# A change to a kernel

A Trainium2 kernel in raw Bass. Each change is traced through the code before it is run; then its result is given, and at the end why.

## The inputs

The reference program's inputs, by name, type and shape:

~~~text
x: float32 [12500, 64]
src: int32 [200000]
dst: int32 [200000]
edge_attr_64: float32 [200000, 64]
edge_type_8: int32 [200000]
edge_weight: float32 [200000]
node_type_4: int32 [12500]
L0_gnn_W1: float32 [64, 64]
L0_gnn_b1: float32 [64]
L0_gnn_W2: float32 [64, 64]
L0_gnn_b2: float32 [64]
L1_gnn_W1: float32 [64, 128]
L1_gnn_b1: float32 [128]
L1_gnn_W2: float32 [128, 64]
L1_gnn_b2: float32 [64]
L2_gnn_W0: float32 [64, 64]
L2_gnn_att0: float32 [1, 128]
L2_gnn_beta0: float32 [1]
L2_gnn_b0: float32 [64]
L2_gnn_W1: float32 [64, 64]
L2_gnn_att1: float32 [1, 128]
L2_gnn_beta1: float32 [1]
L2_gnn_b1: float32 [64]
L2_gnn_rW1: float32 [64, 64]
L2_gnn_rb1: float32 [64]
L2_gnn_rW2: float32 [64, 64]
L2_gnn_rb2: float32 [64]
L3_gnn_k_lin: float32 [4, 64, 64]
L3_gnn_q_lin: float32 [4, 64, 64]
L3_gnn_v_lin: float32 [4, 64, 64]
L3_gnn_a_lin: float32 [4, 64, 64]
L3_gnn_rel_att: float32 [8, 64, 64]
L3_gnn_rel_msg: float32 [8, 64, 64]
L3_gnn_rel_pri: float32 [8]
L3_gnn_skip: float32 [4]
~~~

## The kernel

This version passes the check below. Parts that the changes do not touch are left out, as marked.

~~~python
from contextlib import ExitStack
import concourse.bass as bass
from concourse import mybir
ALU = mybir.AluOpType
ACT = mybir.ActivationFunctionType
AX = mybir.AxisListType
F32 = mybir.dt.float32
BF16 = mybir.dt.bfloat16
I16 = mybir.dt.int16
I32 = mybir.dt.int32
U32 = mybir.dt.uint32
P = 128
C = 4
GE = P * C
# ... lines 15 to 21 stand in the diff
ND = -(-(N + P) // P) * P
# ... lines 23 to 29 stand in the diff
CHUNKS = N // CH
BIG = 2.0 ** 99
LN_EPS = 1e-5
SM_EPS = 1e-16
COS_EPS2 = 1e-16
SLOPE = 0.2
def build(nc, io, out):
    with ExitStack() as ctx:
# ... lines 38 to 49 left out
        def dram(name, shape, dt=F32):
            return nc.dram_tensor(name, shape, dt).ap()
        x1_d, x2_d, x3_d, h1_d, h2_d = (dram(f"{n}_d", (N, F)) for n in ("x1", "x2", "x3", "h1", "h2"))
        src_d = dram("src_d", (GROUPS + 1, P, C), I32)
        rel_d = dram("rel_d", (GROUPS + 1, P, C), I32)
# ... lines 55 to 61 stand in the diff
        stat_d = dram("stat_d", (ND, 3 * 4), BF16)
        stash_d = dram("stash_d", (GROUPS + 1, P, C * (F + 2)))
        reltab_d = dram("reltab_d", (NR * N, 2 * F))
        trash_d = dram("trash_d", (P, C * (F + 2)))
        acc = sb("acc", [P, ND])
        top = sb("top", [P, ND])
        iota16 = sb("iota16", [P, ND], I16)
# ... lines 69 to 72 left out
        ident = sb("ident", [P, P])
        work = sb("work", [P, 5440])
        rows = [sb(f"rows{k}", [P, C, 2 * F]) for k in range(RING)]
        pay = [sb(f"pay{k}", [P, C, F + 1]) for k in range(RING)]
        dwin = [sb(f"dwin{k}", [P, 3 * (F + 2)], BF16) for k in range(RING)]
        idx = [sb(f"idx{k}", [P, C], I32) for k in range(RING)]
        small = sb("small", [P, 256])
        wts = sb("wts", [P, 2400])
        bias = sb("bias", [P, 640])
        bank = [ctx.enter_context(nc.psum_tensor(f"bank{b}", [P, 512], F32)) for b in range(8)]
        onehot = [work[:, k * 512:(k + 1) * 512].rearrange("p (c n) -> p c n", c=C) for k in range(RING)]
        turned = [work[:, 2048 + k * 256:2048 + (k + 1) * 256].bitcast(BF16) for k in range(RING)]
        block_ = [work[:, 3072 + k * 256:3072 + (k + 1) * 256].bitcast(BF16) for k in range(RING)]
# ... lines 86 to 106 left out
        loaded, made, stored, sched = (sem(n) for n in ("loaded", "made", "prep_stored", "sched_stored"))
# ... lines 108 to 111 left out
        QP = GROUPS // 4
        spans = top[0:QP, 8192:8192 + 2048].bitcast(I32).rearrange("p (g e) -> p g e", g=4)
        spansf = acc[0:QP, 10240:10240 + 2048].rearrange("p (g e) -> p g e", g=4)
        lo, hi, nwin = small[0:QP, 0:4], small[0:QP, 4:8], small[0:QP, 8:12]
# ... lines 116 to 122 stand in the diff
        ones = small[:, 40:41]
        prod64 = work[0:64, 3072:3136]
        sg = wts[:, wcols["skip"][0]:wcols["beta"][1]]
        rel_made, windows_made, counts_made, total_made = (sem(n) for n in ("rel_made", "windows_made", "counts_made", "total_made"))
        with nc.Block() as block:
            loads = []
            @block.sync
            def _(sp):
                def load(dst, src):
                    loads.append(1)
                    sp.dma_start(dst, src).then_inc(loaded, 16)
# ... lines 134 to 171 left out
                sp.dma_start(src_d[0:GROUPS].rearrange("g p c -> p g c"), raw_i[1].rearrange("p (g c) -> p g c", c=C)).then_inc(stored, 16)
                sp.dma_start(rel_d[0:GROUPS].rearrange("g p c -> p g c"), raw_i[2].rearrange("p (g c) -> p g c", c=C)).then_inc(stored, 16)
                sp.wait_ge(pooled, 2)
                sp.dma_start(iota_d.rearrange("(p a) b -> p (a b)", p=P), iota_i).then_inc(stored, 16)
                for d in (src_d, rel_d):
                    sp.dma_start(d[GROUPS], zero_i[:, 0:C]).then_inc(stored, 16)
                sp.dma_start(sched_d.rearrange("(p a) b -> p a b", p=P), idle).then_inc(stored, 16)
                sp.dma_start(dsttab_d[N:ND, :].rearrange("(p a) b -> p a b", p=(ND - N) // 2), dpad[0:(ND - N) // 2, :, :]).then_inc(stored, 16)
                sp.dma_start(stat_d[N:ND, :].rearrange("(p a) b -> p a b", p=(ND - N) // 2), dpad[0:(ND - N) // 2, :, 0:12]).then_inc(stored, 16)
                sp.wait_ge(windows_made, 1)
                sp.dma_start(base_d.rearrange("(p a) b -> p (a b)", p=QP), lo_i).then_inc(stored, 16)
                sp.dma_start(nwin_d.rearrange("(p a) b -> p (a b)", p=QP), hi_i).then_inc(stored, 16)
                sp.wait_ge(total_made, 1)
                sp.dma_start(iters_d, total_i).then_inc(stored, 16)
                sp.wait_ge(stored, 16 * 11)
# ... lines 187 to 194 stand in the diff
                nc.gpsimd.iota(iota16[:], pattern=[[1, ND]], base=0, channel_multiplier=0)
                nc.gpsimd.memset(ident[:], 0.0)
                nc.gpsimd.iota(iota_i, pattern=[[1, ND // P]], base=0, channel_multiplier=ND // P).then_inc(pooled, 1)
                pool.wait_ge(pooled, 2)
# ... lines 199 to 201 left out
            def _(dve):
                V = nc.vector
                add, mul = ALU.add, ALU.mult
                chained = [0]
                def link(ins):
                    chained[0] += 1
                    ins.then_inc(made, 1)
                    dve.wait_ge(made, chained[0])
                def show(ins, signal):
                    ins.then_inc(signal, 1)
                    dve.wait_ge(signal, 1)
# ... lines 213 to 229 left out
                link(V.tensor_tensor(hi, hi, lo, ALU.subtract))
                link(V.tensor_scalar(hi, hi, float(P), None, add))
                link(V.tensor_copy(hi_i, hi))
                link(V.tensor_scalar(hi_i, hi_i, 7, None, ALU.arith_shift_right))
# ... lines 234 to 243 stand in the diff
                    for h in range(2):
                        link(V.tensor_tensor(prod64, wts[0:64, g:g + 64], att[:, 64 * h:64 * h + 64], mul))
                        link(V.tensor_reduce(wts[0:64, a + h:a + h + 1], prod64, AX.X, add))
                    link(V.memset(wts[64:65, g + 64:g + 65], 1.0))
# ... lines 248 to 260 left out
            def _(pe):
                pe.wait_ge(counts_made, 1)
                pe.matmul(bank[0][0:1, 0:1], nsum, ones[0:QP, :], start=True, stop=True).then_inc(summed, 1)
            @block.scalar
            def _(act):
                act.wait_ge(loaded, 16 * len(loads))
                nc.scalar.activation(sg, sg, ACT.Exp, scale=-1.0).then_inc(acted, 1)
        with nc.Block() as block:
            @block.sync
            def _(sp):
                steps_n = sp.value_load(iters_d[0:1, 1:2], min_val=GROUPS, max_val=GROUPS * WIN)
# ... lines 272 to 280 stand in the diff
                    with sp.Fori(0, GROUPS) as g:
                        first = sp.value_load(base_d[bass.ds(g, 1), :], min_val=0, max_val=N - 1)
                        count = sp.value_load(nwin_d[bass.ds(g, 1), :], min_val=1, max_val=WIN)
                        with sp.Fori(0, count) as w:
# ... lines 285 to 295 stand in the diff
        def sweep(tag, kind, table=None, index_d=None):
            expand = kind in ("gat", "mix", "hgt")
            online = kind in ("gat", "hgt")
            R = {"sum": F, "sum_attr": 2 * F, "gat": 2, "mix": F + 1, "hgt": F + 1}[kind]
            width = {"sum": F, "sum_attr": F, "gat": F + 2, "mix": F + 2, "hgt": 2 * F}[kind]
            dw = 4 if kind == "mix" else F + 2
            L = dict(onehot=0, turned=0, turn_copied=0, blocked=0, expanded=0,
# ... lines 303 to 305 left out
            if kind in ("sum", "sum_attr"):
                L = dict(onehot=0, summed_=0, added=1)
            if kind == "mix":
                L = dict(onehot=0, turned=0, turn_copied=0, expanded=0, below=1, cos_part=1, gate_kept=1, shifted=1, exped=1,
                         gat_part=2, fused=2, weighed=2, gated=2, paid=3, summed_=3, added=4)
            S = {n: psem(f"{tag}_{n}") for n in L}
            s_idx = [psem(f"{tag}_idx{k}") for k in range(RING)]
            s_rows = [psem(f"{tag}_rows{k}") for k in range(RING)]
            s_dwin = [psem(f"{tag}_dwin{k}") for k in range(RING)] if expand else None
            s_attr = [psem(f"{tag}_attr{k}") for k in range(RING)] if kind == "sum_attr" else None
            s_stash = [psem(f"{tag}_stash{k}") for k in range(RING)] if kind == "gat" else None
            pool_cleared, dve_cleared = psem(f"{tag}_pool_cleared"), psem(f"{tag}_dve_cleared")
            last_rows = "scored" if kind == "gat" else "paid" if kind in ("mix", "hgt") else "summed_"
            by_target = stat_d if kind == "mix" else dsttab_d
            def rowv(k):
                if kind in ("sum", "sum_attr"):
                    return rows[k][:, :, 0:F]
                flat = rows[k][:].rearrange("p c f -> p (c f)")
                return flat[:, 0:C * width].rearrange("p (c f) -> p c f", c=C)
            turn_b, exp_b, sum_b = bank[0:2], bank[2:4], bank[6:8]
# ... lines 326 to 331 stand in the diff
                        eng.sem_inc(S[n], PRIME)
# ... lines 333 to 340 stand in the diff
                    grp[-b] = eng.snap(old_grp[b], min_val=0, max_val=GROUPS)
                return off, grp
# ... lines 343 to 354 stand in the diff
                _, old_off, old_grp = carried[eng.engine.name]
                for b in range(1, lag_off + 1):
                    eng.reg_mov(old_off[b], OFF_IDLE)
                for b in range(1, lag_grp + 1):
# ... lines 359 to 363 left out
            def _(sp):
                sp.wait_ge(pool_cleared, 1)
                sp.wait_ge(dve_cleared, 1)
                for k in range(RING):
                    if expand:
                        sp.dma_start(dwin[k][:, 0:3 * dw], by_target[0:P, :]).then_inc(s_dwin[k], 16)
                    if kind == "mix":
                        sp.dma_start(rowv(k), stash_d[k].rearrange("p (c f) -> p c f", c=C)).then_inc(s_rows[k], 16)
                    if kind == "gat":
                        sp.wait_ge(s_rows[k], 16)
                        sp.dma_start(stash_d[GROUPS].rearrange("p (c f) -> p c f", c=C), rowv(k)).then_inc(s_stash[k], 16)
                        sp.wait_ge(s_stash[k], 16)
                for k in range(RING):
                    if expand:
                        sp.wait_ge(s_dwin[k], 16)
                    if kind == "mix":
                        sp.wait_ge(s_rows[k], 16)
                n = rounds(sp)
                attr_reg = sp.alloc_register(f"{tag}_attr_at") if kind == "sum_attr" else None
                lag_g = 3 if kind == "gat" else 0
# ... lines 384 to 419 stand in the diff
                if online:
                    nc.gpsimd.memset(top[0:R, :], -BIG)
                if expand:
                    for k in range(RING):
# ... lines 424 to 427 left out
                nc.gpsimd.memset(small[:], 0.0).then_inc(pool_cleared, 1)
                if kind == "mix":
                    return
                pool.wait_ge(pool_cleared, 1)
                pool.wait_ge(dve_cleared, 1)
                for k in range(RING):
# ... lines 434 to 455 stand in the diff
                pe.wait_ge(pool_cleared, 1)
# ... lines 457 to 518 stand in the diff
                if not expand:
# ... lines 520 to 536 stand in the diff
                            if kind == "gat":
                                nc.scalar.activation(pay[k][:, :, 0], shift[k], ACT.Exp)
                                nc.scalar.activation(pay[k][:, :, 1], cosine[k], ACT.Exp).then_inc(S["exped"], 1)
                            else:
                                nc.scalar.activation(pay[k][:, :, F], shift[k], ACT.Exp).then_inc(S["exped"], 1)
                            w(act, t, "relus", "fall")
                            nc.scalar.activation(relu2[k % 2][0:R, 0:P], drop[k % 2][0:R, :], ACT.Relu, scale=-1.0)
                            nc.scalar.activation(relu2[k % 2][0:R, P:2 * P], drop[k % 2][0:R, :], ACT.Relu).then_inc(S["relus"], 1)
                            w(act, t, "factors", "relus")
                            w(act, t, "factors", "added", RING)
                            nc.scalar.activation(factor[k][0:R, :], relu2[k % 2][0:R, :], ACT.Exp, scale=-1.0).then_inc(S["factors"], 1)
                        else:
                            k = (u - 1) % RING
                            w(act, t, "exped", "shifted")
                            nc.scalar.activation(shift[k], shift[k], ACT.Exp).then_inc(S["exped"], 1)
# ... lines 552 to 554 left out
                            nc.scalar.activation(pay[k][:, :, F], score[k], ACT.Exp).then_inc(S["gated"], 1)
            @block.vector
            def _(dve):
# ... lines 558 to 566 left out
                V.memset(work[:], 0.0).then_inc(dve_cleared, 1)
                dve.wait_ge(pool_cleared, 1)
                dve.wait_ge(dve_cleared, 1)
                n = rounds(dve)
                back = L["added"]
                gback = 1 if expand else 0
# ... lines 573 to 582 stand in the diff
                        if online:
                            w(dve, t, "max_found", "spread")
                            w(dve, t, "max_found", "blocked")
                            w(dve, t, "max_found", "max_row", RING)
                            dve.nop(nofuse=True)
# ... lines 588 to 594 stand in the diff
                            w(dve, t, "max_hi", "max_found")
                            w(dve, t, "max_hi", "max_edge", RING)
                            signal(V.tensor_copy(gpart[k2][:, 0:1], gmax[k2][:, 0:1]), "max_hi")
                            ex = exp_b[k1 % 2][:, 0:C * dw].rearrange("p (c f) -> p c f", c=C)
# ... lines 599 to 606 left out
                                signal(V.tensor_reduce(score[k1], prod[:], AX.X, ALU.add), "scored")
# ... lines 608 to 624 left out
                                signal(V.tensor_tensor(logit[:, bass.ds(col[u - 1], C)], logit[:, bass.ds(col[u - 1], C)], score[k1], ALU.add), "scored")
# ... lines 626 to 650 left out
                            signal(V.tensor_tensor(score[k2], shift[k2], exk[:, :, 1], ALU.mult), "gat_part")
# ... lines 652 to 659 left out
                        if online:
# ... lines 661 to 672 left out
                            signal(V.tensor_tensor(total_, scaled[0:R, 0:P], scaled[0:R, P:2 * P], ALU.add), "added")
                        else:
                            w(dve, t, "added", "summed_")
                            w(dve, t, "added", "added", 1)
# ... lines 677 to 682 stand in the diff
        score = [small[:, 64 + 4 * k:68 + 4 * k] for k in range(RING)]
        cosine = [small[:, 96 + 4 * k:100 + 4 * k] for k in range(RING)]
        shift = [small[:, 128 + 4 * k:132 + 4 * k] for k in range(RING)]
        gcol = [small[:, 160 + 4 * k:164 + 4 * k] for k in range(RING)]
# ... lines 687 to 718 left out
        def linker(dve, signal, it, per):
            count = [0]
            def link(ins):
                count[0] += 1
                ins.then_inc(signal, 1)
                dve.wait_ge(signal, it * per + count[0])
                assert count[0] <= per
            link.count = count
            return link
        def layernorm(dve, link, y, S, it):
# ... lines 729 to 734 left out
            V.tensor_scalar(m2, m2, 1.0 / F, LN_EPS, ALU.mult, ALU.add).then_inc(S["var_ready"], 1)
# ... lines 736 to 738 left out
        LN_LINKS = 6
        def deviation(act, S, it):
            act.wait_ge(S["var_ready"], it + 1)
            nc.scalar.activation(m3, m2, ACT.Sqrt).then_inc(S["std_ready"], 1)
        def node_mlp(tag, x_in, x_out, w1, b1, w2, b2, k1, m1_, source, extra=None):
            names = ["x_in", "x_turned", "h_ready", "hidden", "relu_ready", "mlp_out", "x_used", "y_ready", "y_stored", "var_ready", "std_ready", "link"]
            S = {n: psem(f"{tag}_{n}") for n in names}
            per = 1 + (1 if extra is not None else 0) + 1 + LN_LINKS - 1
            loads_n = 32 if extra is not None else 16
            with nc.Block() as block:
# ... lines 749 to 767 left out
                def _(pe):
                    with pe.Fori(0, CHUNKS) as it:
                        if source != "sums":
                            pe.wait_ge(S["x_in"], it * loads_n + loads_n)
                            for j in range(J):
                                mm = pe.matmul(bank[0][0:F, j * Q:(j + 1) * Q], x_t[:, j, :], ident[0:Q, 0:Q], start=True, stop=True)
                            mm.then_inc(S["x_turned"], 1)
# ... lines 775 to 777 left out
                        pe.wait_ge(S["relu_ready"], it + 1)
                        for j in range(J):
                            mm = pe.matmul(bank[2][0:Q, j * F:(j + 1) * F], t_b[0:m1_, j * Q:(j + 1) * Q], wt(w2, m1_), start=True, stop=True)
# ... lines 781 to 786 stand in the diff
                        deviation(act, S, it)
                @block.vector
                def _(dve):
                    V = nc.vector
                    with dve.Fori(0, CHUNKS) as it:
                        link = linker(dve, S["link"], it, per)
                        if source == "x_and_sums":
                            dve.wait_ge(S["x_turned"], it + 1)
                            V.tensor_tensor(jp(t_a[0:F, :]), jp(bank[0][0:F, 0:CH]), by_j(acc, F, it), ALU.add).then_inc(S["h_ready"], 1)
# ... lines 796 to 806 left out
                        V.tensor_tensor(y_t, y_t, x_t, ALU.add).then_inc(S["x_used"], 1)
# ... lines 808 to 828 left out
        def node_gat_tables(tag, x_in, layer):
            S = {n: psem(f"{tag}_{n}") for n in ("x_in", "x_turned", "h_ready", "logits", "x_used", "rows_ready", "rows_stored", "var_ready", "std_ready", "link")}
            per = 6 + 4
            with nc.Block() as block:
# ... lines 833 to 848 left out
                def _(pe):
                    with pe.Fori(0, CHUNKS) as it:
                        pe.wait_ge(S["x_in"], it * 16 + 16)
                        for j in range(J):
                            mm = pe.matmul(bank[0][0:F, j * Q:(j + 1) * Q], x_t[:, j, :], ident[0:Q, 0:Q], start=True, stop=True)
                        mm.then_inc(S["x_turned"], 1)
                        pe.wait_ge(S["h_ready"], it + 1)
                        for j in range(J):
                            mm = pe.matmul(bank[1][0:Q, 2 * j:2 * j + 2], t_a[0:F, j * Q:(j + 1) * Q], wt(f"U{layer}"), start=True, stop=True)
# ... lines 858 to 863 stand in the diff
                def _(dve):
                    V = nc.vector
                    V.memset(work[0:Q, 2600:2600 + 528], 1.0).then_inc(S["rows_ready"], 1)
# ... lines 867 to 888 left out
        def node_stats(tag, layer):
            S = {n: psem(f"{tag}_{n}") for n in ("rows_copied", "stats_turned", "stats_ready", "stats_stored", "link", "cos_exped")}
            stat_t = jf(area(Q, 2600, 16), 4)
            mix = wts[0:Q, wcols["mix"][0] + 2 * layer:wcols["mix"][0] + 2 * layer + 2]
            per = 4 + 4
            with nc.Block() as block:
# ... lines 895 to 904 left out
                def _(act):
                    nc.scalar.activation(ecos[:], ecos[:], ACT.Exp).then_inc(S["cos_exped"], 1)
                    act.wait_ge(S["cos_exped"], 1)
                @block.tensor
                def _(pe):
                    with pe.Fori(0, CHUNKS) as it:
                        pe.wait_ge(S["rows_copied"], it + 1)
                        for j in range(J):
                            pe.matmul(bank[0][0:Q, 4 * j:4 * j + 1], t_a[0:1, j * Q:(j + 1) * Q], ident[0:1, 0:1], start=True, stop=True)
                            mm = pe.matmul(bank[0][0:Q, 4 * j + 1:4 * j + 3], t_b[0:2, j * Q:(j + 1) * Q], ident[0:2, 0:2], start=True, stop=True)
# ... lines 915 to 985 left out
        def typed(link, last, x):
            V = nc.vector
            for t in range(NT):
                ins = V.tensor_tensor(typed_t[:, :, t, :], x, wide(masks[t]), ALU.mult)
# ... lines 990 to 1094 left out
        def node_last(tag, x_in):
            S = {n: psem(f"{tag}_{n}") for n in ("x_in", "h_ready", "sums_turned", "typed", "turned", "half0", "half1", "mapped", "x_used",
                                                "y_ready", "y_stored", "var_ready", "std_ready", "link")}
            per = 5 + 4 + NT - 1 + LN_LINKS
            wa = wt("A", P).rearrange("p (h e) -> p h e", h=2)
            with nc.Block() as block:
                @block.sync
                def _(sp):
                    def load(at_it):
                        sp.dma_start(x_t, chunk(x_in, at_it)).then_inc(S["x_in"], 16)
                        sp.dma_start(typ_i, types[bass.ds(at_it * Q, Q), :]).then_inc(S["x_in"], 16)
# ... lines 1106 to 1117 left out
                def _(pe):
                    with pe.Fori(0, CHUNKS) as it:
                        pe.wait_ge(S["h_ready"], it + 1)
                        for j in range(J):
                            mm = pe.matmul(bank[2][0:Q, j * (F + 1):(j + 1) * (F + 1)], t_c[0:F + 1, j * Q:(j + 1) * Q],
                                           ident[0:F + 1, 0:F + 1], start=True, stop=True)
                        mm.then_inc(S["sums_turned"], 1)
# ... lines 1125 to 1128 left out
                        for j in range(J):
                            for h in range(2):
                                mm = pe.matmul(bank[3][0:Q, j * F:(j + 1) * F], (t_a, t_b)[h][:, j * Q:(j + 1) * Q], wa[:, h, :],
                                               start=h == 0, stop=h == 1)
# ... lines 1133 to 1138 stand in the diff
                        deviation(act, S, it)
                @block.vector
                def _(dve):
                    V = nc.vector
                    with dve.Fori(0, CHUNKS) as it:
# ... lines 1144 to 1154 left out
                        dve.wait_ge(S["turned"], it + 1)
# ... lines 1156 to 1158 left out
                        V.tensor_tensor(y_t, jf(bank[3][0:Q, 0:256]), x_t, ALU.add).then_inc(S["x_used"], 1)
# ... lines 1160 to 1190 left out
def kernel(**inputs):
# ... lines 1192 to 1196 left out
    arrays, io = {}, {}
    for name in _INS:
# ... lines 1199 to 1207 left out
        io[name] = nc.dram_tensor(f"in_{name}_dram", a.shape, _mybir.dt.from_np(a.dtype), kind="ExternalInput").ap()
# ... lines 1209 to 1212 left out
~~~

## The check

Each version is built for the chip and then run in the instruction-level simulator with its race detector on. The run must end, and the outputs must be finite and agree with the reference within bounds. A version can fail by a data race, a semaphore race, a deadlock, NaN or inf, wrong values, a read of memory that it has not written, or a refusal by the build. The simulator fills memory that was never written with NaN and refuses most reads of bytes that still belong to an earlier tile.

## Change 1, to the kernel above

~~~diff
--- before.py
+++ after.py
@@ -15,7 +15,8 @@
 N, E, F = 12500, 200000, 64
 NT, NR = 4, 8
 FULL = E // GE
-GROUPS = -(-(FULL + 1) // C) * C
+STEPS = 8
+GROUPS = -(-(FULL + 1) // STEPS) * STEPS
 TAIL = E - GE
 OVER = (FULL + 1) * GE - E
 WIN = -(-N // P)
@@ -23,7 +24,7 @@
 OFF_IDLE = N
 RING = 4
 LAG = 4
-ROUNDS = -(-(GROUPS * WIN + LAG + RING) // (RING * P)) * P
+ROUNDS = -(-(GROUPS * WIN + LAG + STEPS) // (STEPS * P)) * P
 PRIME = 8
 Q, J = 125, 4
 CH = Q * J
@@ -55,7 +56,7 @@
         iota_d = dram("iota_d", (ND, 1), I32)
         base_d = dram("base_d", (GROUPS, 1), I32)
         nwin_d = dram("nwin_d", (GROUPS, 1), I32)
-        sched_d = dram("sched_d", (ROUNDS, 2 * RING), I32)
+        sched_d = dram("sched_d", (ROUNDS, 2 * STEPS), I32)
         iters_d = dram("iters_d", (1, 2), I32)
         srctab_d = dram("srctab_d", (N, F + 2))
         dsttab_d = dram("dsttab_d", (ND, 3 * (F + 2)), BF16)
@@ -116,7 +117,7 @@
         lo_i, hi_i = small[0:QP, 16:20].bitcast(I32), small[0:QP, 20:24].bitcast(I32)
         nsum = small[0:QP, 24:25]
         total, total_i = small[0:1, 32:34], small[0:1, 36:38].bitcast(I32)
-        idle = work[:, 0:ROUNDS // P * 2 * RING].bitcast(I32).rearrange("p (a b) -> p a b", b=2 * RING)
+        idle = work[:, 0:ROUNDS // P * 2 * STEPS].bitcast(I32).rearrange("p (a b) -> p a b", b=2 * STEPS)
         iota_i = work[:, 1024:1024 + ND // P].bitcast(I32)
         dpad = work[:, 1200:1200 + 3 * (F + 2)].bitcast(BF16).rearrange("p (a b) -> p a b", a=2)
         zero_i = work[:, 2048:2048 + C].bitcast(I32)
@@ -187,8 +188,8 @@
             @block.gpsimd
             def _(pool):
                 nc.gpsimd.memset(wts[:], 0.0).then_inc(pooled, 1)
-                nc.gpsimd.memset(idle[:, :, 0:RING], OFF_IDLE)
-                nc.gpsimd.memset(idle[:, :, RING:], GROUPS)
+                nc.gpsimd.memset(idle[:, :, 0:STEPS], OFF_IDLE)
+                nc.gpsimd.memset(idle[:, :, STEPS:], GROUPS)
                 nc.gpsimd.memset(zero_i, 0)
                 nc.gpsimd.memset(dpad, 0.0)
                 nc.gpsimd.memset(ones, 1.0)
@@ -234,10 +235,10 @@
                 show(V.tensor_copy(nwin, hi_i), windows_made)
                 show(V.tensor_reduce(nsum, nwin, AX.X, add), counts_made)
                 dve.wait_ge(summed, 1)
-                link(V.tensor_scalar(total[:, 0:1], bank[0][0:1, 0:1], float(LAG + RING - 1), None, add))
+                link(V.tensor_scalar(total[:, 0:1], bank[0][0:1, 0:1], float(LAG + STEPS - 1), None, add))
                 link(V.tensor_copy(total[:, 1:2], bank[0][0:1, 0:1]))
                 link(V.tensor_copy(total_i, total))
-                show(V.tensor_scalar(total_i[:, 0:1], total_i[:, 0:1], 2, None, ALU.arith_shift_right), total_made)
+                show(V.tensor_scalar(total_i[:, 0:1], total_i[:, 0:1], STEPS.bit_length() - 1, None, ALU.arith_shift_right), total_made)
                 for i in range(2):
                     g, a = wcols[f"G{i}"][0], wcols[f"U{i}"][0]
                     att = bs(f"att{i}", 64)
@@ -272,9 +273,9 @@
                 at_reg, off_reg, place_reg = (sp.alloc_register(n) for n in ("step_at", "step_off", "step_place"))
                 cells = sched_d.rearrange("r (q b) -> (r q) b", b=1)
                 with sp.If(steps_n == GROUPS):
-                    sp.dma_start(sched_d[0:QP, 0:RING], base_d.rearrange("(r q) b -> r (q b)", q=RING)).then_inc(sched, 16)
-                    sp.dma_start(sched_d[0:QP, RING:2 * RING],
-                                 iota_d[0:GROUPS, :].rearrange("(r q) b -> r (q b)", q=RING)).then_inc(sched, 16)
+                    sp.dma_start(sched_d[0:GROUPS // STEPS, 0:STEPS], base_d.rearrange("(r q) b -> r (q b)", q=STEPS)).then_inc(sched, 16)
+                    sp.dma_start(sched_d[0:GROUPS // STEPS, STEPS:2 * STEPS],
+                                 iota_d[0:GROUPS, :].rearrange("(r q) b -> r (q b)", q=STEPS)).then_inc(sched, 16)
                     sp.wait_ge(sched, 32)
                 with sp.Else():
                     sp.reg_mov(at_reg, 0)
@@ -285,11 +286,11 @@
                             s = sp.snap(at_reg, min_val=0, max_val=GROUPS * WIN - 1)
                             sp.reg_mov(off_reg, first + w * P)
                             o = sp.snap(off_reg, min_val=0, max_val=N - 1)
-                            place = s * 2 - s % RING
+                            place = s * 2 - s % STEPS
                             sp.reg_mov(place_reg, place)
-                            place = sp.snap(place_reg, min_val=0, max_val=2 * RING * ROUNDS - RING - 1)
+                            place = sp.snap(place_reg, min_val=0, max_val=2 * STEPS * ROUNDS - STEPS - 1)
                             sp.dma_start(cells[bass.ds(place, 1), :], iota_d[bass.ds(o, 1), :]).then_inc(sched, 16)
-                            sp.dma_start(cells[bass.ds(place + RING, 1), :], iota_d[bass.ds(g, 1), :]).then_inc(sched, 16)
+                            sp.dma_start(cells[bass.ds(place + STEPS, 1), :], iota_d[bass.ds(g, 1), :]).then_inc(sched, 16)
                             sp.reg_add(at_reg, at_reg, 1)
                             sp.wait_ge(sched, (s + 1) * 32)
                             sp.nop(nofuse=True)
@@ -326,6 +327,8 @@
             spread_b, max_b = bank[4], bank[5]
             def w(eng, t, mine, name, ring=0):
                 eng.wait_ge(S[name], t[0] + (t[1] - L[mine] + L[name] + 1 + PRIME - ring))
+            def landed(eng, sem_, i, u, lag, per=16):
+                eng.wait_ge(sem_, i * (per * (STEPS // RING)) + ((u - lag) // RING + 1) * per + 16)
             def prime(eng, *names):
                 for n in names:
                     if n in S:
@@ -333,8 +336,8 @@
             def load_round(eng, i, lag_off, lag_grp):
                 regs, old_off, old_grp = carried[eng.engine.name]
                 eng.load(regs, sched_d[bass.ds(i, 1), :])
-                off = {u: eng.snap(regs[u], min_val=0, max_val=N) for u in range(RING)}
-                grp = {u: eng.snap(regs[RING + u], min_val=0, max_val=GROUPS) for u in range(RING)}
+                off = {u: eng.snap(regs[u], min_val=0, max_val=N) for u in range(STEPS)}
+                grp = {u: eng.snap(regs[STEPS + u], min_val=0, max_val=GROUPS) for u in range(STEPS)}
                 for b in range(1, lag_off + 1):
                     off[-b] = eng.snap(old_off[b], min_val=0, max_val=N)
                 for b in range(1, lag_grp + 1):
@@ -343,12 +346,12 @@
             def carry_round(eng, lag_off, lag_grp):
                 regs, old_off, old_grp = carried[eng.engine.name]
                 for b in range(1, lag_off + 1):
-                    eng.reg_mov(old_off[b], regs[RING - b])
+                    eng.reg_mov(old_off[b], regs[STEPS - b])
                 for b in range(1, lag_grp + 1):
-                    eng.reg_mov(old_grp[b], regs[2 * RING - b])
+                    eng.reg_mov(old_grp[b], regs[2 * STEPS - b])
             def idle_before(eng, lag_off, lag_grp):
                 if eng.engine.name not in carried:
-                    regs = [eng.alloc_register(f"round_{q}") for q in range(2 * RING)]
+                    regs = [eng.alloc_register(f"round_{q}") for q in range(2 * STEPS)]
                     old_off = [eng.alloc_register(f"old_off_{q}") for q in range(RING + 1)]
                     old_grp = [eng.alloc_register(f"old_grp_{q}") for q in range(RING + 1)]
                     carried[eng.engine.name] = regs, old_off, old_grp
@@ -384,36 +387,36 @@
                 idle_before(sp, 0, lag_g)
                 with sp.Fori(0, n) as i:
                     off, grp = load_round(sp, i, 0, lag_g)
-                    i4, i16 = sp.snap(i * RING), sp.snap(i * 16)
-                    for u in range(RING):
-                        t = (i4, u)
+                    i4 = sp.snap(i * STEPS)
+                    for u in range(STEPS):
+                        t, k = (i4, u), u % RING
                         sp.wait_ge(S[last_rows], i4 + (u + L[last_rows] + 1 + PRIME - RING))
                         sp.nop(nofuse=True)
                         if kind != "mix":
-                            sp.dma_start(idx[u][:], index_d[bass.ds(grp[u], 1), :, :].rearrange("g p c -> (g p) c")).then_inc(s_idx[u], 16)
+                            sp.dma_start(idx[k][:], index_d[bass.ds(grp[u], 1), :, :].rearrange("g p c -> (g p) c")).then_inc(s_idx[k], 16)
                         else:
-                            sp.dma_start(rowv(u), stash_d[bass.ds(grp[u], 1), :, :].rearrange("g p (c f) -> (g p) c f", c=C)).then_inc(s_rows[u], 16)
+                            sp.dma_start(rowv(k), stash_d[bass.ds(grp[u], 1), :, :].rearrange("g p (c f) -> (g p) c f", c=C)).then_inc(s_rows[k], 16)
                         if kind == "sum_attr":
                             sp.reg_alu(attr_reg, grp[u] * GE, TAIL, ALU.min)
                             e = sp.snap(attr_reg, min_val=0, max_val=TAIL)
-                            sp.dma_start(rows[u][:, :, F:2 * F],
-                                         io["edge_attr_64"][bass.ds(e, GE), :].rearrange("(p c) f -> p c f", c=C)).then_inc(s_attr[u], 16)
+                            sp.dma_start(rows[k][:, :, F:2 * F],
+                                         io["edge_attr_64"][bass.ds(e, GE), :].rearrange("(p c) f -> p c f", c=C)).then_inc(s_attr[k], 16)
                         if expand:
                             w(sp, t, "expanded", "expanded", RING)
                             sp.nop(nofuse=True)
-                            sp.dma_start(dwin[u][:, 0:3 * dw], by_target[bass.ds(off[u], P), :]).then_inc(s_dwin[u], 16)
+                            sp.dma_start(dwin[k][:, 0:3 * dw], by_target[bass.ds(off[u], P), :]).then_inc(s_dwin[k], 16)
                         if kind == "gat":
-                            k = (u - 3) % RING
-                            sp.wait_ge(s_rows[k], i * 64 + (16 if u < 3 else 80))
+                            j = (u - 3) % RING
+                            landed(sp, s_rows[j], i, u, 3, 64)
                             sp.nop(nofuse=True)
-                            sp.wait_ge(s_stash[u], i16 + (16 if u == 0 else 32))
+                            landed(sp, s_stash[k], i, u, 1)
                             sp.nop(nofuse=True)
                             sp.dma_start(stash_d[bass.ds(grp[u - 3], 1), :, :].rearrange("g p (c f) -> (g p) c f", c=C),
-                                         rowv(k)).then_inc(s_stash[k], 16)
+                                         rowv(j)).then_inc(s_stash[j], 16)
                     carry_round(sp, 0, lag_g)
                 if kind == "gat":
                     for k in range(RING):
-                        sp.wait_ge(s_stash[k], n * 16 + 16)
+                        sp.wait_ge(s_stash[k], n * (16 * (STEPS // RING)) + 16)
                         sp.nop(nofuse=True)
             @block.gpsimd
             def _(pool):
@@ -434,22 +437,21 @@
                     nc.gpsimd.dma_start(rowv(k), table[0:P * C, :].rearrange("(p c) f -> p c f", c=C)).then_inc(s_rows[k], 16)
                 n = rounds(pool)
                 with pool.Fori(0, n) as i:
-                    i4, i16 = pool.snap(i * RING), pool.snap(i * 16)
-                    for u in range(RING):
-                        pool.wait_ge(s_idx[u], i16 + 16)
+                    i4 = pool.snap(i * STEPS)
+                    for u in range(STEPS):
+                        k = u % RING
+                        pool.wait_ge(s_idx[k], i * (16 * (STEPS // RING)) + (u // RING + 1) * 16)
                         pool.wait_ge(S[last_rows], i4 + (u + L[last_rows] + 1 + PRIME - RING))
                         if kind == "gat":
-                            pool.wait_ge(s_stash[u], i16 + (16 if u == 0 else 32))
-                        pool.wait_ge(s_rows[u], i * 64 + 16)
+                            landed(pool, s_stash[k], i, u, 1)
+                        landed(pool, s_rows[k], i, u, RING, 64)
                         pool.nop(nofuse=True)
                         for c in range(C):
                             nc.gpsimd.indirect_dma_start(
-                                out=rowv(u)[:, c, :], out_offset=None, in_=table,
-                                in_offset=bass.IndirectOffsetOnAxis(ap=idx[u][:, c:c + 1].bitcast(U32), axis=0)).then_inc(s_rows[u], 16)
+                                out=rowv(k)[:, c, :], out_offset=None, in_=table,
+                                in_offset=bass.IndirectOffsetOnAxis(ap=idx[k][:, c:c + 1].bitcast(U32), axis=0)).then_inc(s_rows[k], 16)
             def rows_in(eng, i, u, lag):
-                k = (u - lag) % RING
-                per = 16 if kind == "mix" else 64
-                eng.wait_ge(s_rows[k], i * per + (16 if u < lag else per + 16))
+                landed(eng, s_rows[(u - lag) % RING], i, u, lag, 16 if kind == "mix" else 64)
             @block.tensor
             def _(pe):
                 prime(pe, "turned", "expanded", "spread", "max_row", "max_edge", "summed_")
@@ -457,62 +459,69 @@
                 pe.wait_ge(dve_cleared, 1)
                 n = rounds(pe)
                 with pe.Fori(0, n) as i:
-                    i4 = pe.snap(i * RING)
-                    for u in range(RING):
-                        t = (i4, u)
+                    i4 = pe.snap(i * STEPS)
+                    for u in range(STEPS):
+                        t, k = (i4, u), u % RING
                         if expand:
                             w(pe, t, "turned", "onehot")
                             w(pe, t, "turned", "turn_copied", 2)
                             if online:
                                 w(pe, t, "turned", "blocked", 2)
                             for c in range(C):
-                                mm = pe.transpose(turn_b[u % 2][:, c * P:(c + 1) * P], onehot[u][:, c, :], ident[:])
+                                mm = pe.transpose(turn_b[u % 2][:, c * P:(c + 1) * P], onehot[k][:, c, :], ident[:])
                             mm.then_inc(S["turned"], 1)
                         if online:
-                            k = (u - 2) % RING
+                            j = (u - 2) % RING
                             w(pe, t, "max_row", "max_found")
                             w(pe, t, "max_row", "top_moved", 1)
                             w(pe, t, "max_row", "shifted", 1)
-                            src = gmax[k][:, 0:2] if kind == "gat" else gmax[k][:, 0:1].to_broadcast([P, R])
+                            src = gmax[j][:, 0:2] if kind == "gat" else gmax[j][:, 0:1].to_broadcast([P, R])
                             pe.transpose(max_b[0:R, 0:P], src, ident[:]).then_inc(S["max_row"], 1)
                             w(pe, t, "max_edge", "max_split")
                             for c in range(C):
                                 for q in range(3):
-                                    mm = pe.matmul(max_b[:, 128 + c:129 + c], turned[k][:, c * P:(c + 1) * P], gpart[k][:, q:q + 1],
+                                    mm = pe.matmul(max_b[:, 128 + c:129 + c], turned[j][:, c * P:(c + 1) * P], gpart[j][:, q:q + 1],
                                                    start=q == 0, stop=q == 2)
                             mm.then_inc(S["max_edge"], 1)
-                        if expand:
-                            w(pe, t, "expanded", "turn_copied")
-                            pe.wait_ge(s_dwin[u], i * 16 + 32)
-                            w(pe, t, "expanded", "scored" if online else "gat_part", 2)
+                        def expand_rows():
+                            if expand:
+                                w(pe, t, "expanded", "turn_copied")
+                                landed(pe, s_dwin[k], i, u, 0)
+                                w(pe, t, "expanded", "scored" if online else "gat_part", 2)
+                                for c in range(C):
+                                    for q in range(3):
+                                        mm = pe.matmul(exp_b[u % 2][:, c * dw:(c + 1) * dw], turned[k][:, c * P:(c + 1) * P],
+                                                       dwin[k][:, q * dw:(q + 1) * dw], start=q == 0, stop=q == 2)
+                                mm.then_inc(S["expanded"], 1)
+                        def sum_rows():
+                            j = (u - L["summed_"]) % RING
+                            w(pe, t, "summed_", {"gat": "exped", "mix": "paid", "hgt": "paid"}.get(kind, "onehot"))
+                            w(pe, t, "summed_", "added", 2)
+                            if not expand:
+                                rows_in(pe, i, u, 0)
+                            if kind == "sum_attr":
+                                pe.wait_ge(s_attr[k], i * (16 * (STEPS // RING)) + (u // RING + 1) * 16)
                             for c in range(C):
-                                for q in range(3):
-                                    mm = pe.matmul(exp_b[u % 2][:, c * dw:(c + 1) * dw], turned[u][:, c * P:(c + 1) * P],
-                                                   dwin[u][:, q * dw:(q + 1) * dw], start=q == 0, stop=q == 2)
-                            mm.then_inc(S["expanded"], 1)
+                                if kind == "sum":
+                                    lhs = rows[j][:, c, 0:F]
+                                elif kind == "sum_attr":
+                                    lhs = rows[j][:, c, :]
+                                else:
+                                    lhs = pay[j][:, c, 0:R]
+                                mm = pe.matmul(sum_b[j % 2][0:R, 0:P], lhs, onehot[j][:, c, :], start=c == 0, stop=c == C - 1)
+                            mm.then_inc(S["summed_"], 1)
+                        if kind == "mix":
+                            sum_rows()
+                        expand_rows()
                         if online:
-                            k = (u - 1) % RING
+                            j = (u - 1) % RING
                             w(pe, t, "spread", "scored")
                             w(pe, t, "spread", "max_found", 1)
                             for c in range(C):
-                                mm = pe.transpose(spread_b[:, c * P:(c + 1) * P], score[k][:, c:c + 1].to_broadcast([P, P]), ident[:])
+                                mm = pe.transpose(spread_b[:, c * P:(c + 1) * P], score[j][:, c:c + 1].to_broadcast([P, P]), ident[:])
                             mm.then_inc(S["spread"], 1)
-                        k = (u - L["summed_"]) % RING
-                        w(pe, t, "summed_", {"gat": "exped", "mix": "paid", "hgt": "paid"}.get(kind, "onehot"))
-                        w(pe, t, "summed_", "added", 2)
-                        if not expand:
-                            rows_in(pe, i, u, 0)
-                        if kind == "sum_attr":
-                            pe.wait_ge(s_attr[u], i * 16 + 16)
-                        for c in range(C):
-                            if kind == "sum":
-                                lhs = rows[k][:, c, 0:F]
-                            elif kind == "sum_attr":
-                                lhs = rows[k][:, c, :]
-                            else:
-                                lhs = pay[k][:, c, 0:R]
-                            mm = pe.matmul(sum_b[k % 2][0:R, 0:P], lhs, onehot[k][:, c, :], start=c == 0, stop=c == C - 1)
-                        mm.then_inc(S["summed_"], 1)
+                        if kind != "mix":
+                            sum_rows()
             @block.scalar
             def _(act):
                 prime(act, "turn_copied", "blocked", "exped", "relus", "factors", "gated")
@@ -520,17 +529,18 @@
                     return
                 act.wait_ge(pool_cleared, 1)
                 act.wait_ge(dve_cleared, 1)
+                nc.scalar.activation(warm, warm, ACT.Exp)
                 n = rounds(act)
                 with act.Fori(0, n) as i:
-                    i4 = act.snap(i * RING)
-                    for u in range(RING):
-                        t = (i4, u)
+                    i4 = act.snap(i * STEPS)
+                    for u in range(STEPS):
+                        t, k = (i4, u), u % RING
                         w(act, t, "turn_copied", "turned")
                         w(act, t, "turn_copied", "summed_" if kind == "mix" else "max_edge", RING)
-                        nc.scalar.copy(turned[u], turn_b[u % 2][:, :]).then_inc(S["turn_copied"], 1)
+                        nc.scalar.copy(turned[k], turn_b[u % 2][:, :]).then_inc(S["turn_copied"], 1)
                         if online:
                             w(act, t, "blocked", "max_found", RING)
-                            nc.scalar.activation(block_[u], turn_b[u % 2][:, :], ACT.Copy, bias=-BIG, scale=BIG).then_inc(S["blocked"], 1)
+                            nc.scalar.activation(block_[k], turn_b[u % 2][:, :], ACT.Copy, bias=-BIG, scale=BIG).then_inc(S["blocked"], 1)
                             k = (u - 2) % RING
                             w(act, t, "exped", "shifted")
                             w(act, t, "exped", "summed_", RING)
@@ -573,10 +583,10 @@
                 idle_before(dve, back, gback)
                 with dve.Fori(0, n) as i:
                     off, grp = load_round(dve, i, back, gback)
-                    i4 = dve.snap(i * RING)
+                    i4 = dve.snap(i * STEPS)
                     col = {u: dve.snap(grp[u] * C) for u in grp}
-                    for u in range(RING):
-                        t = (i4, u)
+                    for u in range(STEPS):
+                        t, k = (i4, u), u % RING
                         k1, k2, k3 = (u - 1) % RING, (u - 2) % RING, (u - 3) % RING
                         def signal(ins, name):
                             ins.then_inc(S[name], 1)
@@ -588,7 +598,7 @@
                             signal(V.tensor_tensor_reduce(out=block_[k2], in0=spread_b[:, :], in1=block_[k2], scale=1.0, scalar=-BIG,
                                                           op0=ALU.add, op1=ALU.max, accum_out=gmax[k2][:, 0:1]), "max_found")
                         w(dve, t, "onehot", "summed_", RING)
-                        signal(V.tensor_tensor(onehot[u], iota16[:, bass.ds(off[u], P)].unsqueeze(1).to_broadcast([P, C, P]),
+                        signal(V.tensor_tensor(onehot[k], iota16[:, bass.ds(off[u], P)].unsqueeze(1).to_broadcast([P, C, P]),
                                                dstf[:, bass.ds(col[u], C)].unsqueeze(2).to_broadcast([P, C, P]),
                                                ALU.is_equal), "onehot")
                         if online:
@@ -677,6 +687,7 @@
                             signal(V.tensor_tensor(total_, total_, sum_b[k % 2][0:R, 0:P], ALU.add), "added")
                     carry_round(dve, back, gback)
         carried = {}
+        warm = small[:, 240:241]
         gmax = [sb(f"gmax{k}", [P, 2]) for k in range(RING)]
         gpart = [sb(f"gpart{k}", [P, 4], BF16) for k in range(RING)]
         grest = sb("grest", [P, 1])
@@ -781,6 +792,7 @@
                         mm.then_inc(S["mlp_out"], 1)
                 @block.scalar
                 def _(act):
+                    nc.scalar.activation(warm, warm, ACT.Sqrt)
                     with act.Fori(0, CHUNKS) as it:
                         act.wait_ge(S["hidden"], it + 1)
                         nc.scalar.activation(t_b[0:m1_, :], bank[1][0:m1_, 0:CH], ACT.Relu, bias=bs(b1, m1_)).then_inc(S["relu_ready"], 1)
@@ -858,6 +870,7 @@
                         mm.then_inc(S["logits"], 1)
                 @block.scalar
                 def _(act):
+                    nc.scalar.activation(warm, warm, ACT.Sqrt)
                     with act.Fori(0, CHUNKS) as it:
                         deviation(act, S, it)
                 @block.vector
@@ -1133,6 +1146,7 @@
                         mm.then_inc(S["mapped"], 1)
                 @block.scalar
                 def _(act):
+                    nc.scalar.activation(warm, warm, ACT.Sqrt)
                     with act.Fori(0, CHUNKS) as it:
                         act.wait_ge(S["turned"], it + 1)
                         nc.scalar.copy(t_a, bank[0][:, 0:CH]).then_inc(S["half0"], 1)
~~~

### Trace

1. Hunks in order.
   - Constants: STEPS = 8, GROUPS, ROUNDS.
   - `sched_d` width, `idle` view, two idle memsets, and the round count (`LAG + STEPS - 1`, shift by 3).
   - Schedule fill: two bulk DMAs, and the `place` arithmetic of the slow path.
   - New `landed`; `load_round`, `carry_round` and `idle_before` over 8 steps.
   - SP loop: idx, rows, s_attr, dwin, s_stash by k.
   - Pool gather loop and `rows_in`.
   - PE loop: buffers by k or j; for mix, `sum_rows` runs before `expand_rows`.
   - ACT and DVE loops by k.
   - New `warm = small[:, 240:241]` with one Exp per expanding sweep and one Sqrt in three node phases.

2. Sizes. FULL = 390. GROUPS = ceil(391/8)*8 = 392, unchanged, so QP = 98. WIN = 98. ROUNDS = ceil(38428/1024)*128 = 38*128 = 4864. `idle` is 38*16 = 608 words, the same as 76*8, and ends below `iota_i` at 1024. `idle[:, :, 0:STEPS]` and `idle[:, :, STEPS:]` fill all 16 columns.

3. Round count. The smallest sum is 392: (392 + 11) >> 3 = 50 rounds, steps 0..399. The last group, 391, with the largest lag of 4 needs step 395, which is inside. The largest sum is 38416: 38427 >> 3 = 4803, below 4864. A sum of 8m+5 gives (8m+16) >> 3 = m+2 rounds, and 8m+9 steps are needed of 8m+16. A sum of 8m+4 gives m+1 rounds and needs exactly 8m+8. The tail is covered.

4. Schedule cells. The fast path takes `base_d` (392,1) to (49,8), matching `sched_d[0:GROUPS // STEPS, 0:STEPS]`; the iota half lands in columns 8..15. Slow path: s = 7 gives 14-7 = 7 and 15; s = 8 gives 16 and 24; s = 9 gives 17 and 25. With 16 cells per row these are row 0 column 7, then row 1 columns 0 and 1. The top s, 38415, gives 76830-7 = 76823, below 2*8*4864-9 = 77815. Correct.

5. Registers. `regs` has 16 entries; carry takes `regs[STEPS - b]`, so b = 1 is step 7, and `regs[2 * STEPS - b]` is group 7. `off` then has keys -lag..7, so `off[u - b]` exists for every u. DVE keeps 16+10 allocated registers, plus up to 12 snaps of off, 9 of grp, 9 of col and i4, about 57 if every snap takes its own. Does that exceed a register file? The Trainium skill does not say, and no printed line gives a limit. This stays an open build risk.

6. Is `landed` right for rows in Pool? `s_rows[k]` begins at 16 from the priming load, then gets 64 per gather, two per round. Pool uses lag 4: u = 0 gives (-4)//4+1 = 0, wait 128i+16, all earlier rounds. u = 4 gives 128i+80, the gather of step 0. u = 7 gives 3//4+1 = 1, the gather of step 3. For a consumer at lag 3, u = 2 has j = 3 and waits 128i+16; u = 3 has j = 0 and waits 128i+80; u = 7 has j = 0 and waits 128i+144. Every value is the full completion count, never a partial one. For mix, per = 16 and one DMA per step follow the same form.

7. Stash. At step u the store increments `s_stash[(u-3)%4]`, so slot 0 moves at u = 3 and 7. At u = 0 the wait is 32i+16, at u = 4 it is 32i+32 after step 3. Slot 1 moves at u = 0 and 4: u = 1 waits 32i+32, u = 5 waits 32i+48. The next round's u = 0 waits for both slot 0 stores. The final wait n*32+16 equals the total for each slot. Only one store per slot is in flight.

8. The unprimed ones. `s_idx[k]` waits 32i+16 for u < 4 and 32i+32 otherwise; s_attr is the same. The primed `s_dwin[k]` with lag 0 waits 32i+32, then 32i+48. SP reissues `idx[k]` only after `last_rows` of the group four steps back, which followed its gathers. dwin reuse waits on `expanded` with ring 4. With i4 = 8i, each `w` threshold still rises by one per step.

9. Mix reorder: can PE stall for ever? At iteration t `sum_rows` waits `paid`: t-3+3+1 = t+1, so DVE's paid of the same iteration. `added` with ring 2 asks t, the previous iteration. Does DVE need expanded(t) before paid(t)? Its stages read at lag 1 or more: `below` for group t-1 needs count t, from expanded(t-1). onehot(t) needs summed_ count t-0+3+1-4 = t, from iteration t-1. ACT's turn_copied(t) needs turned(t), issued by PE before the sum, and summed_(t-1). gat_part(t) needs exped for group t-2, iteration t-1; paid(t) needs gated for group t-3, iteration t-1. Finally added(t) needs summed_ at t-4+3+1 = t, again iteration t-1. No wait asks for expanded(t). At t = 0 the primed 8 lets the lag-1 stage through. Parts of the DVE mix lines are left out, but the lags in L fix these edges if they use `w`.

10. Does the reorder lose a protection? ACT overwrites `turned[k]` after summed_(t-1). PE matmuls complete in program order, and expanded(t-4) still precedes summed_(t-1). `exp_b[u % 2]` keeps its gat_part ring-2 wait.

11. Names. The PE closures are called at once; `sum_rows` sets its own j, and k stays u%RING for `expand_rows`. For the sum kinds L["summed_"] = 0, so j = k. In ACT `turned[k]` and `block_[k]` use k before its rebinding to (u-2). DVE uses `onehot[k]` with nothing printed rebinding k before it; the older `sum_b[k % 2]` needs a binding in left-out lines, since the old loop had none at its head.

12. Who writes `warm` first? In a sweep, Pool's `memset(small[:], 0.0)` increments `pool_cleared`, and ACT waits on it before Exp: exp(0) = 1, finite. Node phases read what a sweep left, 0 or 1, so Sqrt is legal and finite, provided a sweep precedes the first node phase and no temporary sits in column 240. The order of phases and lines 687 to 718 are left out. The printed score, cosine, shift and gcol end at column 176. The one in-place ACT instruction per block reads SBUF fp32 and writes SBUF. Later ACT work follows it in FIFO order; it shares no bytes with the printed work.

13. Weighing. The counts, ring slots, schedule addressing and mix order all agree. The remaining doubts are a register limit at build, and the content of column 240 before the first Sqrt. The riskiest new access is PE's early `sum_rows` in mix, closed by `w(pe, t, "summed_", ... "paid")` asking only for stages fed by expanded(t-1). The forecast is a pass.

Verdict before the run: it passes the check (chance of passing: 77 in 100).

### Result

The version passed the check.

## Why change 1 passed

A near version failed with a data race:

~~~text
RaceCondition: Single-core race (core 0)
WRITE(stash_d) without proper synchronization with prior op WRITE(stash_d) that updates a0_stash1 to 32, but this WRITE only waited on a0_stash1 >= 16. Both are SDMA packets (numbered per (queue, engine) ring, over the whole run, in the order their producers registered them): prior is packets on HWDGE queue of SP (qSPDynamicHW) engines 0,1,2,3,4,5,6,7,8,9,10,11,12,13,14,15 (#1453 on engine 0); current is packets on HWDGE queue of SP (qSPDynamicHW) engines 0,1,2,3,4,5,6,7,8,9,10,11,12,13,14,15 (#1456 on engine 0): same ring (engine 0), but no packet from #1453 up to (not including) #1456 carrie [cut]
[cut]
~~~

From that version to this one:

~~~diff
--- before.py
+++ after.py
@@ -410,5 +410,5 @@
                             landed(sp, s_rows[j], i, u, 3, 64)
                             sp.nop(nofuse=True)
-                            landed(sp, s_stash[k], i, u, 4)
+                            landed(sp, s_stash[k], i, u, 1)
                             sp.nop(nofuse=True)
                             sp.dma_start(stash_d[bass.ds(grp[u - 3], 1), :, :].rearrange("g p (c f) -> (g p) c f", c=C),
@@ -444,5 +444,5 @@
                         pool.wait_ge(S[last_rows], i4 + (u + L[last_rows] + 1 + PRIME - RING))
                         if kind == "gat":
-                            landed(pool, s_stash[k], i, u, 4)
+                            landed(pool, s_stash[k], i, u, 1)
                         landed(pool, s_rows[k], i, u, RING, 64)
                         pool.nop(nofuse=True)
~~~

The easiest place to break is the `gat` stash. Step `u` stores group `u - 3` and increments `s_stash[(u - 3) % 4]`, so the store of step `u - 1` is always on slot `u % 4`. `landed(sp, s_stash[k], i, u, 1)` asks for exactly that store: `u = 1` waits slot 1 for 32i+32, `u = 4` waits slot 0 for 32i+32, `u = 5` waits slot 1 for 32i+48. Each store therefore lands before the next is issued.

That matters across slots, because idle steps store to one row, `stash_d[GROUPS]`. With lag 4, `u = 1` of round 0 asks only for 16. The message says just this: the prior write takes `a0_stash1` to 32, the current one waited for 16. The pair is likely the stores of steps 0 and 1. Their groups `grp[-3]` and `grp[-2]` would both be `GROUPS`, set in lines left out.

The DMA page of the Trainium skill gives the rule: a DMA's write is not ordered after an earlier DMA's write on the same queue, and a wait for the full completion count orders it.

The same lag guards Pool, whose gather refills `rowv(k)`, the buffer that the store of step `u - 1` reads. With lag 4 that access may still be ordered, since Pool also waits for the `idx[k]` load that SP issues after that store on the same queue, and its writes come after the store's reads on each engine that both use (not run on its own).

Elsewhere the per-round multiplier `STEPS // RING` matches two uses of each slot per round.

On a chip. No chip run of this version is shown, and a pass in the simulator leaves that open.

The trace in hindsight. The forecast was right. Step 7 decided the riskiest place: its values 32i+16, 32i+32 and 32i+48 recount correctly. It argued per slot, though ("Only one store per slot is in flight"). The waits do more: one store in flight over all slots. The step did not mention that idle groups share `stash_d[GROUPS]`, nor that Pool's refill waits with the same lag. Step 13 ranked the mix reorder as riskiest instead; its waits in step 9 recount correctly.



The pass settles step 5's register doubt for the build, and shows no fault from column 240 in step 12. Steps 9, 11 and 12 rested partly on left-out lines: the DVE mix stages, the binding of `k`, and the phase order.

To carry over. When a loop over ring slots is unrolled further and its semaphore waits are rewritten with a lag, recount which store each wait covers, and check whether stores from different slots can hit one DRAM row, such as an idle row, since one queue does not order them.
